# A change to a kernel

A Trainium2 kernel in Tile for eight cores. Each change is traced through the code before it is run; then its result is given, and at the end why.

## The inputs

From the reference program:

~~~python
kernel_name = 'mk_xattn_ffn_d2_seqx_r4_0dec0f'
~~~

The reference program's inputs, by name, type and shape, before any split over the cores:

~~~text
x: bfloat16 [4, 512, 512]
ctx_1024: bfloat16 [4, 512, 256]
L0_xattn_Wq: bfloat16 [128, 256]
L0_xattn_bq: bfloat16 [128]
L0_xattn_Wk: bfloat16 [128, 256]
L0_xattn_bk: bfloat16 [128]
L0_ffn_router_w: bfloat16 [512, 16]
L0_ffn_gate_w: bfloat16 [16, 512, 192]
L0_ffn_up_w: bfloat16 [16, 512, 192]
L0_ffn_down_w: bfloat16 [16, 192, 512]
L1_xattn_in_proj_w: bfloat16 [512, 256]
L1_xattn_conv_w: bfloat16 [512, 1, 4]
L1_xattn_conv_b: bfloat16 [512]
L1_xattn_x_proj_w: bfloat16 [48, 512]
L1_xattn_dt_proj_w: bfloat16 [512, 16]
L1_xattn_dt_proj_b: bfloat16 [512]
L1_xattn_A_log: bfloat16 [512, 16]
L1_xattn_D: bfloat16 [512]
L1_ffn_gate_w: bfloat16 [8, 512]
L1_ffn_w1: bfloat16 [8, 512, 2048]
L1_ffn_b1: bfloat16 [8, 2048]
L1_ffn_w2: bfloat16 [8, 2048, 512]
L1_ffn_b2: bfloat16 [8, 512]
~~~

## The kernel

This version passes the check below.

~~~python
import concourse.bass as bass
from concourse import mybir
from concourse.bass import RemoteDMATransfer
from concourse.libnrt import (
    PhysicalAddress,
    get_dma_mask_from_physical,
    logical_to_physical_core_id,
)
from concourse.masks import make_identity
FP32 = mybir.dt.float32
BF16 = mybir.dt.bfloat16
FP16 = mybir.dt.float16
U32 = mybir.dt.uint32
AF = mybir.ActivationFunctionType
ALU = mybir.AluOpType
AX = mybir.AxisListType
ET = mybir.EngineType
GROUP = [list(range(8))]
def input_shard_spec():
    bb = ("core_a", "core_b")
    return {
        "x": (bb, "hbm", None),
        "ctx_1024": (bb, None, None),
        "L1_xattn_dt_proj_w": ("hbm", None),
        "L1_xattn_dt_proj_b": ("hbm",),
        "L1_xattn_A_log": ("hbm", None),
        "L1_xattn_D": ("hbm",),
    }
def _phys(arm, rank):
    lg = arm.logical - arm.logical % 8 + rank
    return logical_to_physical_core_id(lg, arm.node_id_4, trn_type="TRN2")
def _engines(src, dst, taken, count):
    free = get_dma_mask_from_physical(src, dst) & ~taken
    mine = [e for e in range(16) if free >> e & 1][:count]
    assert len(mine) == count, (src, dst, hex(free))
    return sum(1 << e for e in mine)
def kernel(tc, ins, outs):
    nc = tc.nc
    out = outs[0]
    V, S, G, T = nc.vector, nc.scalar, nc.gpsimd, nc.tensor
    pid = nc.sync.partition_id()
    half = pid % 2
    own_row = nc.sync.snap(half * 256)
    oth_row = nc.sync.snap(256 - half * 256)
    from contextlib import ExitStack, nullcontext
    es = ExitStack()
    const = es.enter_context(tc.tile_pool(name="const", bufs=1))
    keep = es.enter_context(tc.tile_pool(name="keep", bufs=1))
    small = es.enter_context(tc.tile_pool(name="small", bufs=2))
    big = ExitStack()
    wpool = big.enter_context(tc.tile_pool(name="wpool", bufs=4))
    spool = big.enter_context(tc.tile_pool(name="spool", bufs=3))
    dpool = big.enter_context(tc.tile_pool(name="dpool", bufs=8))
    front = big.enter_context(tc.tile_pool(name="front", bufs=1))
    ps_mm = es.enter_context(tc.tile_pool(name="ps_mm", bufs=3, space=bass.MemoryType.PSUM))
    ps_tr = es.enter_context(tc.tile_pool(name="ps_tr", bufs=1, space=bass.MemoryType.PSUM))
    ps_acc = es.enter_context(tc.tile_pool(name="ps_acc", bufs=1, space=bass.MemoryType.PSUM))
    Gx = keep.tile([128, 4, 256], BF16, name="Gx")
    parts = keep.tile([1, 8, 8], FP32, name="parts")
    allo = [keep.tile([128, 8, w], BF16, name=f"allo{i}") for i, w in enumerate((512, 256, 256))]
    cc = es.enter_context(tc.collective(replica_groups=GROUP, shared_outs=[Gx[:], parts[:]] + [t[:] for t in allo], sems=5))
    gw, uw, dw = ins["L0_ffn_gate_w"], ins["L0_ffn_up_w"], ins["L0_ffn_down_w"]
    dwf = dw[:, :, :].rearrange("e f d -> (e f) d")
    def load_pair(j):
        gu = wpool.tile([128, 2, 2, 768], BF16, name="gu")
        nc.sync.dma_start(out=gu[:, 0, :, :], in_=gw[2 * j:2 * j + 2, :, :].rearrange("e (p k) f -> p e (k f)", k=4))
        nc.sync.dma_start(out=gu[:, 1, :, :], in_=uw[2 * j:2 * j + 2, :, :].rearrange("e (p k) f -> p e (k f)", k=4))
        dn = wpool.tile([128, 3, 512], BF16, name="dn")
        nc.sync.dma_start(out=dn[:], in_=dwf[384 * j:384 * j + 384, :].rearrange("(c p) d -> p c d", p=128))
        return gu, dn
    def transposes(tag, srcs, ident, dt):
        pool = ps_tr if tag == "trp" else (ps_mm if tag == "mm" else ps_acc)
        rows = srcs[0].shape[0]
        cols = srcs[0].shape[1]
        t = pool.tile([128, 1024 if dt != FP32 else 512], dt, name=tag, tag=tag)
        for i, s in enumerate(srcs):
            T.transpose(t[0:cols, i * rows:(i + 1) * rows], s, ident[0:rows, 0:rows])
        return t[0:cols, 0:len(srcs) * rows]
    front_order = tc.manual_schedule(engines={ET.PE, ET.Activation, ET.DVE, ET.SP})
    front_order.__enter__()
    idf = const.tile([128, 128], FP32, name="idf")
    make_identity(nc, idf[:])
    ctx_sb = front.tile([128, 4, 256], BF16, name="ctx_sb")
    inw = front.tile([128, 4, 256], BF16, name="inw")
    w_in = ins["L1_xattn_in_proj_w"]
    cw = const.tile([128, 4, 4], BF16, name="cw")
    w_cv = ins["L1_xattn_conv_w"]
    prm = front.tile([16, 128], BF16, name="prm")
    xpw = front.tile([48, 2, 256], BF16, name="xpw")
    w_xp = ins["L1_xattn_x_proj_w"]
    w_cb = ins["L1_xattn_conv_b"]
    dtw = const.tile([128, 2, 16], BF16, name="dtw")
    alog = const.tile([128, 2, 16], BF16, name="alog")
    wqk = front.tile([128, 2, 256], BF16, name="wqk")
    xs = front.tile([128, 2, 512], BF16, name="xs")
    rtw = const.tile([128, 4, 16], BF16, name="rtw")
    g8 = const.tile([8, 512], BF16, name="g8")
    b1a = const.tile([128, 128], BF16, name="b1a")
    b2a = const.tile([8, 512], BF16, name="b2a")
    with nc.allow_non_contiguous_dma(reason="small parameter loads"):
        nc.sync.dma_start(out=ctx_sb[:], in_=ins["ctx_1024"][:, :, :].rearrange("o (c p) d -> p (o c) d", p=128))
        nc.scalar.dma_start(out=wqk[:, 0, :], in_=ins["L0_xattn_Wq"][:, :])
        nc.scalar.dma_start(out=wqk[:, 1, :], in_=ins["L0_xattn_Wk"][:, :])
        nc.sync.dma_start(out=inw[:, 0:2, :], in_=w_in[bass.ds(own_row, 256), :].rearrange("(c p) d -> p c d", p=128))
        nc.sync.dma_start(out=inw[:, 2:4, :], in_=w_in[bass.ds(oth_row, 256), :].rearrange("(c p) d -> p c d", p=128))
        nc.scalar.dma_start(out=prm[8:9, :], in_=ins["L0_xattn_bq"][:].rearrange("(o p) -> o p", o=1))
        nc.scalar.dma_start(out=prm[9:10, :], in_=ins["L0_xattn_bk"][:].rearrange("(o p) -> o p", o=1))
        nc.sync.dma_start(out=cw[:, 0:2, :], in_=w_cv[bass.ds(own_row, 256), :, :].rearrange("(c p) o k -> p c (o k)", p=128))
        nc.sync.dma_start(out=cw[:, 2:4, :], in_=w_cv[bass.ds(oth_row, 256), :, :].rearrange("(c p) o k -> p c (o k)", p=128))
        nc.sync.dma_start(out=prm[0:2, :], in_=w_cb[bass.ds(own_row, 256)].rearrange("(c p) -> c p", p=128))
        nc.sync.dma_start(out=prm[2:4, :], in_=w_cb[bass.ds(oth_row, 256)].rearrange("(c p) -> c p", p=128))
        nc.scalar.dma_start(out=prm[4:6, :], in_=ins["L1_xattn_dt_proj_b"][:].rearrange("(c p) -> c p", p=128))
        nc.scalar.dma_start(out=prm[6:8, :], in_=ins["L1_xattn_D"][:].rearrange("(c p) -> c p", p=128))
        nc.sync.dma_start(out=xpw[:, 0, :], in_=w_xp[:, bass.ds(own_row, 256)])
        nc.sync.dma_start(out=xpw[:, 1, :], in_=w_xp[:, bass.ds(oth_row, 256)])
        nc.sync.dma_start(out=xs[:], in_=ins["x"][:, :, :].rearrange("o (m p) d -> p (o m) d", p=128))
        nc.sync.dma_start(out=dtw[:], in_=ins["L1_xattn_dt_proj_w"][:, :].rearrange("(c p) r -> p c r", p=128))
        nc.sync.dma_start(out=alog[:], in_=ins["L1_xattn_A_log"][:, :].rearrange("(c p) n -> p c n", p=128))
        nc.sync.dma_start(out=rtw[:], in_=ins["L0_ffn_router_w"][:, :].rearrange("(p k) e -> p k e", k=4))
    wts = [load_pair(0), load_pair(1)]
    S.preload_act_table_set("silu_and_others")
    warm = front.tile([128, 512], BF16, name="warm", tag="xdh")
    V.memset(warm[:], 0.0)
    idb = const.tile([128, 128], BF16, name="idb")
    V.tensor_copy(idb[:], idf[:])
    idh = const.tile([128, 128], FP16, name="idh")
    V.tensor_copy(idh[:], idf[:])
    xi = front.tile([128, 4, 516], FP16, name="xi")
    V.memset(xi[:, :, 0:4], 0.0)
    mhalf = const.tile([128, 2], FP32, name="mhalf")
    V.memset(mhalf[:], -0.5)
    epst = const.tile([128, 1], FP32, name="epst")
    V.memset(epst[:], 1e-5)
    ones = const.tile([128, 128], FP32, name="ones")
    V.memset(ones[:], 1.0)
    def mm_tile():
        return ps_mm.tile([128, 512], FP32, name="mm", tag="mm")
    def acc_tile(tag):
        return ps_acc.tile([128, 512], FP32, name=tag, tag=tag)
    pw = acc_tile("ya1")
    for i in range(7):
        T.matmul(pw[:], lhsT=warm[:, 0:128], rhs=warm[:], start=True, stop=True)
    def ln_stats(src):
        mv = small.tile([128, 2, 2], FP32, name="mv")
        for m in range(2):
            st = small.tile([128, 6], FP32, name="st")
            V.bn_stats(st[:], src[:, m, :])
            V.bn_aggr(mv[:, m, :], st[:])
        rstd = small.tile([128, 2], FP32, name="rstd")
        V.tensor_scalar(out=rstd[:], in0=mv[:, :, 1], scalar1=1e-5, scalar2=None, op0=ALU.add)
        G.tensor_tensor(out=rstd[:], in0=rstd[:], in1=mhalf[:], op=ALU.pow)
        nm = small.tile([128, 2], FP32, name="nm")
        V.scalar_tensor_tensor(out=nm[:], in0=mv[:, :, 0], scalar=-1.0, in1=rstd[:], op0=ALU.mult, op1=ALU.mult)
        return mv, rstd, nm
    ctxT = front.tile([128, 2, 512], BF16, name="ctxT")
    inT = front.tile([128, 2, 512], BF16, name="inT")
    tp = transposes("trp", [ctx_sb[:, c, k * 128:(k + 1) * 128] for k in range(2) for c in range(4)], idb, BF16)
    V.tensor_copy(ctxT[:].rearrange("p a b -> p (a b)"), tp)
    wqkT = front.tile([128, 2, 2, 128], BF16, name="wqkT")
    tp = transposes("acc1", [wqk[:, j, k * 128:(k + 1) * 128] for j in range(2) for k in range(2)], idb, BF16)
    V.tensor_copy(wqkT[:].rearrange("p a b c -> p (a b c)"), tp)
    tp = transposes("acc0", [inw[:, c, k * 128:(k + 1) * 128] for c in range(2) for k in range(2)], idb, BF16)
    V.tensor_copy(inT[:, :, 0:256].rearrange("p k (c f) -> p c k f", c=2), tp.rearrange("p (c k f) -> p c k f", c=2, k=2))
    tp = transposes("trp", [inw[:, c, k * 128:(k + 1) * 128] for c in range(2, 4) for k in range(2)], idb, BF16)
    V.tensor_copy(inT[:, :, 256:512].rearrange("p k (c f) -> p c k f", c=2), tp.rearrange("p (c k f) -> p c k f", c=2, k=2))
    diag = front.tile([128, 4, 4, 128], FP16, name="diag")
    for c in range(4):
        G.tensor_tensor(out=diag[:, c, :, :], in0=idf[:].rearrange("p (o f) -> p o f", o=1).broadcast_to([128, 4, 128]),
                        in1=cw[:, c, :].rearrange("p (k o) -> p k o", o=1).broadcast_to([128, 4, 128]), op=ALU.mult)
    qk = front.tile([128, 2, 512], FP32, name="qk")
    pq = [acc_tile(f"acc{1 - j}") for j in range(2)]
    for j in range(2):
        for k in range(2):
            T.matmul(pq[j][:], lhsT=wqkT[:, j, k, :], rhs=ctxT[:, k, :], start=(k == 0), stop=(k == 1))
    prmT = const.tile([128, 16], FP32, name="prmT")
    for c in range(4):
        p = mm_tile()
        for k in range(2):
            T.matmul(p[:], lhsT=inT[:, k, c * 128:(c + 1) * 128], rhs=ctxT[:, k, :], start=(k == 0), stop=(k == 1))
        if c % 2 == 0:
            S.copy(xi[:, c, 4:516], p[:])
        else:
            V.tensor_copy(xi[:, c, 4:516], p[:])
        if c == 1:
            tp = transposes("ya0", [prm[0:10, :]], idb, BF16)
            V.tensor_copy(prmT[:, 0:10], tp)
    cb, dtb, Df, bqk = prmT[:, 0:4], prmT[:, 4:6], prmT[:, 6:8], prmT[:, 8:10]
    V.tensor_scalar(out=qk[:, 0, :], in0=pq[0][:], scalar1=bqk[:, 0:1], scalar2=None, op0=ALU.add)
    S.activation(qk[:, 1, :], pq[1][:], AF.Identity, bias=bqk[:, 1:2])
    xpT = const.tile([128, 4, 48], BF16, name="xpT")
    tp = transposes("ya0", [xpw[:, c // 2, (c % 2) * 128:(c % 2 + 1) * 128] for c in range(4)], idb, BF16)
    V.tensor_copy(xpT[:].rearrange("p a b -> p (a b)"), tp)
    dtT = const.tile([16, 256], FP32, name="dtT")
    u = keep.tile([128, 4, 512], FP16, name="u")
    pes, negmax = [None] * 4, [None] * 4
    def energy(mt):
        p = acc_tile(("acc0", "acc1", "ya0", "ya1")[mt])
        T.matmul(p[:], lhsT=qk[:, 0, mt * 128:(mt + 1) * 128], rhs=qk[:, 1, :], start=True, stop=True)
        nmx = small.tile([128, 1], FP32, name=f"nmx{mt}")
        V.tensor_reduce(out=nmx[:], in_=p[:], axis=AX.X, op=ALU.max, negate=True)
        pes[mt], negmax[mt] = p, nmx
    PT = front.tile([128, 4, 512], FP16, name="PT")
    sums, probs = [None] * 4, [None] * 4
    def softmax_exp(mt):
        pe = front.tile([128, 512], FP16, name="pe", bufs=2)
        sm = small.tile([128, 1], FP32, name=f"sm{mt}")
        S.activation(pe[:], pes[mt][:], AF.Exp, bias=negmax[mt][:], accum_out=sm[:])
        sums[mt], probs[mt] = sm, pe
    def softmax_norm(mt):
        rs = small.tile([128, 1], FP32, name="rs")
        V.reciprocal(rs[:], sums[mt][:])
        ph = front.tile([128, 512], FP16, name="ph", bufs=2)
        V.tensor_scalar(out=ph[:], in0=probs[mt][:], scalar1=rs[:], scalar2=None, op0=ALU.mult)
        probs[mt] = ph
    def softmax_transpose(mt):
        t = transposes("trp" if mt % 2 == 0 else "mm", [probs[mt][:, k * 128:(k + 1) * 128] for k in range(4)], idh, FP16)
        src = t.rearrange("p (k j) -> p k j", k=4)
        if mt % 2 == 0:
            V.tensor_copy(PT[:, :, mt * 128:(mt + 1) * 128], src)
        else:
            S.copy(PT[:, :, mt * 128:(mt + 1) * 128], src)
    def warm_pe(n):
        for _ in range(n):
            T.matmul(acc_tile("acc0")[:], lhsT=idb[:], rhs=ctxT[:, 0, :], start=True, stop=True)
    xT = front.tile([128, 4, 256], BF16, name="xT", tag="ctx_sb")
    for c in range(4):
        p = mm_tile()
        for k in range(4):
            T.matmul(p[:], lhsT=diag[:, c, k, :], rhs=xi[:, c, 1 + k:513 + k], start=(k == 0), stop=(k == 3))
        S.activation(u[:, c, :], p[:], AF.Silu, bias=cb[:, c:c + 1])
        if c == 0:
            tp = transposes("trp", [dtw[:, k, :] for k in range(2)], idb, BF16)
            V.tensor_copy(dtT[:], tp)
        if c == 1:
            tp = transposes("trp", [xs[:, m, k * 128:(k + 1) * 128] for k in range(4) for m in range(2)], idb, BF16)
            V.tensor_copy(xT[:].rearrange("p a b -> p (a b)"), tp)
            mv1, rstd1, nm1 = ln_stats(xs)
            x1 = keep.tile([128, 2, 512], FP32, name="x1")
    S.preload_act_table_set("natural_log_exp_and_others")
    energy(0)
    pxd = mm_tile()
    for c in range(4):
        T.matmul(pxd[0:48, :], lhsT=xpT[:, c, :], rhs=u[:, c, :], start=(c == 0), stop=(c == 3))
    energy(1)
    xdf = front.tile([16, 512], FP32, name="xdf")
    S.copy(xdf[:], pxd[0:16, :])
    xdh = front.tile([48, 512], FP16, name="xdh", tag="xdh")
    V.tensor_copy(xdh[:], pxd[0:48, :])
    bc_dram = nc.dram_tensor("bc_scratch", [32, 512], FP16)
    nc.sync.dma_start(out=bc_dram[:, :], in_=xdh[16:48, :])
    BC = keep.tile([128, 2, 16, 512], FP16, name="BC")
    for n0, w in ((0, 2), (2, 2), (4, 4), (8, 4), (12, 4)):
        for j in range(2):
            nc.sync.dma_start(
                out=BC[:, j, n0:n0 + w, :].rearrange("p a b -> p (a b)"),
                in_=bc_dram[j * 16 + n0:j * 16 + n0 + w, :].rearrange("a b -> (a b)").rearrange("(o f) -> o f", o=1).broadcast_to([128, w * 512]),
            )
    wts += [load_pair(2), load_pair(3)]
    nc.sync.dma_start(out=g8[:], in_=ins["L1_ffn_gate_w"][:, :])
    nc.sync.dma_start(out=b1a[:], in_=ins["L1_ffn_b1"][:, :].rearrange("e (c p) -> (e c) p", p=128))
    nc.sync.dma_start(out=b2a[:], in_=ins["L1_ffn_b2"][:, :])
    dt = keep.tile([128, 2, 512], FP32, name="dt")
    du = keep.tile([128, 2, 512], BF16, name="du")
    Aneg = const.tile([128, 2, 16], FP32, name="Aneg")
    S.activation(Aneg[:], alog[:], AF.Exp)
    V.tensor_scalar(out=Aneg[:], in0=Aneg[:], scalar1=-1.0, scalar2=None, op0=ALU.mult)
    softmax_exp(0)
    softmax_exp(1)
    softmax_norm(0)
    softmax_norm(1)
    pd = [mm_tile() for _ in range(2)]
    for c in range(2):
        T.matmul(pd[c][:], lhsT=dtT[:, c * 128:(c + 1) * 128], rhs=xdf[:], start=True, stop=True)
    softmax_transpose(0)
    def softplus(c):
        ex = dpool.tile([128, 512], FP32, name="dA", tag="dA")
        S.activation(ex[:], pd[c][:], AF.Abs, bias=dtb[:, c:c + 1])
        rl = dpool.tile([128, 512], FP32, name="dA", tag="dA")
        S.activation(rl[:], pd[c][:], AF.Relu, bias=dtb[:, c:c + 1])
        S.activation(ex[:], ex[:], AF.Exp, scale=-1.0)
        lg = dpool.tile([128, 512], FP32, name="dA", tag="dA")
        S.activation(lg[:], ex[:], AF.Ln, bias=1.0)
        return ex, rl, lg
    def softplus_fix(c, ex, rl, lg, mid=None):
        t1 = front.tile([128, 512], FP32, name="t1", tag=("xi", "diag")[c])
        E = V if c == 0 else G
        E.tensor_scalar(out=t1[:], in0=ex[:], scalar1=-0.5, scalar2=1.0, op0=ALU.mult, op1=ALU.add)
        E.tensor_tensor(out=t1[:], in0=t1[:], in1=ex[:], op=ALU.mult)
        if mid:
            mid()
        mk = front.tile([128, 512], mybir.dt.uint8, name="mk")
        V.tensor_scalar(out=mk[:], in0=ex[:], scalar1=2.0 ** -9, scalar2=None, op0=ALU.is_lt)
        V.copy_predicated(lg[:], mk[:], t1[:])
        E.tensor_tensor(out=dt[:, c, :], in0=rl[:], in1=lg[:], op=ALU.add)
        E.tensor_tensor(out=du[:, c, :], in0=dt[:, c, :], in1=u[:, c, :], op=ALU.mult)
    sp0 = softplus(0)
    energy(2)
    energy(3)
    softmax_transpose(1)
    softmax_exp(2)
    softmax_exp(3)
    warm_pe(5)
    sp1 = softplus(1)
    def mid():
        softmax_norm(2)
        softmax_norm(3)
        softmax_transpose(2)
        softmax_transpose(3)
    softplus_fix(0, *sp0, mid=mid)
    for m in range(2):
        S.activation(x1[:, m, :], xs[:, m, :], AF.Identity, bias=nm1[:, m:m + 1])
    softplus_fix(1, *sp1)
    mv2 = small.tile([128, 2, 2], FP32, name="mv")
    rstd2 = small.tile([128, 2], FP32, name="rstd")
    nm2 = small.tile([128, 2], FP32, name="nm")
    x2n = front.tile([128, 2, 512], FP16, name="x2n", tag="inw")
    x2T = keep.tile([128, 4, 256], FP16, name="x2T")
    for m in range(2):
        p = mm_tile()
        for k in range(4):
            T.matmul(p[:], lhsT=xT[:, k, m * 128:(m + 1) * 128], rhs=PT[:, k, :], start=(k == 0), stop=(k == 3))
        V.scalar_tensor_tensor(out=x1[:, m, :], in0=p[:], scalar=rstd1[:, m:m + 1], in1=x1[:, m, :], op0=ALU.mult, op1=ALU.add)
        st = small.tile([128, 6], FP32, name="st")
        V.bn_stats(st[:], x1[:, m, :])
        V.bn_aggr(mv2[:, m, :], st[:])
        S.activation(rstd2[:, m:m + 1], mv2[:, m, 1:2], AF.Ln, bias=epst[:])
        S.activation(rstd2[:, m:m + 1], rstd2[:, m:m + 1], AF.Exp, scale=-0.5)
    acc = [acc_tile(f"acc{m}") for m in range(2)]
    for m in range(2):
        T.matmul(acc[m][:], lhsT=idf[:], rhs=x1[:, m, :], start=True, stop=False)
    for m in range(2):
        V.scalar_tensor_tensor(out=nm2[:, m:m + 1], in0=mv2[:, m, 0:1], scalar=-1.0, in1=rstd2[:, m:m + 1], op0=ALU.mult, op1=ALU.mult)
        V.tensor_scalar(out=x2n[:, m, :], in0=x1[:, m, :], scalar1=rstd2[:, m:m + 1], scalar2=nm2[:, m:m + 1], op0=ALU.mult, op1=ALU.add)
        t = transposes("trp" if m == 0 else "mm", [x2n[:, m, :].rearrange("p (q k) -> p k q", k=4)[:, k, :] for k in range(4)], idh, FP16)
        if m == 0:
            S.copy(x2T[:, :, 0:128], t.rearrange("p (k q) -> p k q", k=4))
        else:
            V.tensor_copy(x2T[:, :, 128:256], t.rearrange("p (k q) -> p k q", k=4))
    comb = keep.tile([128, 2, 16], FP32, name="comb")
    plg = mm_tile()
    t8 = small.tile([128, 2, 8], FP32, name="t8")
    nmr = small.tile([128, 2], FP32, name="nmr")
    den = small.tile([128, 2], FP32, name="den")
    es_ = small.tile([128, 2, 16], FP32, name="es_")
    lgr = small.tile([128, 2, 16], FP32, name="lgr")
    for m in range(2):
        for k in range(4):
            T.matmul(plg[:, m * 16:(m + 1) * 16], lhsT=x2T[:, k, m * 128:(m + 1) * 128], rhs=rtw[:, k, :], start=(k == 0), stop=(k == 3))
    V.tensor_copy(lgr[:].rearrange("p m e -> p (m e)"), plg[:, 0:32])
    for m in range(2):
        V.max(t8[:, m, :], lgr[:, m, :])
    V.tensor_scalar(out=nmr[:], in0=t8[:, :, 0], scalar1=-1.0, scalar2=None, op0=ALU.mult)
    for m in range(2):
        S.activation(es_[:, m, :], lgr[:, m, :], AF.Exp, bias=nmr[:, m:m + 1])
    for m in range(2):
        V.scalar_tensor_tensor(out=es_[:, m, :], in0=lgr[:, m, :], scalar=t8[:, m, 1:2], in1=es_[:, m, :], op0=ALU.is_ge, op1=ALU.mult)
    V.tensor_reduce(out=den[:], in_=es_[:], axis=AX.X, op=ALU.add)
    V.reciprocal(den[:], den[:])
    for m in range(2):
        routed = V.tensor_scalar(out=comb[:, m, :], in0=es_[:, m, :], scalar1=den[:, m:m + 1], scalar2=0.5, op0=ALU.mult, op1=ALU.mult)
    front_order.__exit__(None, None, None)
    ya = [ps_acc.tile([128, 512], FP32, name=f"ya{m}", tag=f"ya{m}") for m in range(2)]
    class Pair:
        def __init__(self, j):
            self.j = j
            self.gu, self.dn = wts[j] if j < 4 else load_pair(j)
            self.hh = spool.tile([128, 2, 384], BF16, name="hh", bufs=2)
            self.p = [[None, None], [None, None]]
            self.th, self.uc, self.s1 = [None] * 2, [None] * 2, [None] * 2
        def up(self, m, w):
            p = self.p[m][w] = mm_tile()
            for k in range(4):
                T.matmul(p[:, 0:384], lhsT=x2T[:, k, m * 128:(m + 1) * 128],
                         rhs=self.gu[:, w, :, k * 192:(k + 1) * 192], start=(k == 0), stop=(k == 3))
        def tanh(self, m):
            self.th[m] = spool.tile([128, 384], FP32, name="th", bufs=2)
            tanhs[:] = [S.activation(self.th[m][:], self.p[m][0][:, 0:384], AF.Tanh, scale=0.5)]
        def weigh(self, m):
            self.uc[m] = spool.tile([128, 384], BF16, name="uc", bufs=2)
            for e in range(2):
                S.activation(self.uc[m][:, e * 192:(e + 1) * 192], self.p[m][1][:, e * 192:(e + 1) * 192], AF.Copy,
                             scale=comb[:, m, 2 * self.j + e:2 * self.j + e + 1])
        def gate(self, m):
            self.s1[m] = spool.tile([128, 384], BF16, name="s1", bufs=2)
            V.scalar_tensor_tensor(out=self.s1[m][:], in0=self.th[m][:], scalar=1.0, in1=self.p[m][0][:, 0:384], op0=ALU.add, op1=ALU.mult)
        def product(self, m):
            V.tensor_tensor(out=self.hh[:, m, :], in0=self.s1[m][:], in1=self.uc[m][:], op=ALU.mult)
        def transpose(self):
            self.t = transposes("trp", [self.hh[:, m, c * 128:(c + 1) * 128] for m in range(2) for c in range(3)], idb, BF16)
        def copy(self):
            self.hT = spool.tile([128, 768], BF16, name="hT", bufs=2)
            S.copy(self.hT[:], self.t)
        def down(self):
            for c, m in [(c, m) for c in range(3) for m in range(2)] if self.j < 7 else [(c, m) for m in range(2) for c in range(3)]:
                T.matmul(acc[m][:], lhsT=self.hT[:, (m * 3 + c) * 128:(m * 3 + c + 1) * 128], rhs=self.dn[:, c, :],
                         start=False, stop=(self.j == 7 and c == 2))
    diagD = const.tile([128, 2, 128], FP16, name="diagD")
    for c in range(2):
        V.tensor_scalar(out=diagD[:, c, :], in0=idf[:], scalar1=Df[:, c:c + 1], scalar2=None, op0=ALU.mult)
    exps, tanhs = [], []
    pool_units = {(1, 1), (3, 1), (5, 0), (7, 0), (5, 1), (6, 1)}
    class Unit:
        def __init__(self, q, c):
            self.q, self.c, self.n, self.dA = q, c, 2 * q, [None] * 2
        def inp(self):
            c, n = self.c, self.n
            if n == 0:
                T.matmul(ya[c][:], lhsT=diagD[:, c, :], rhs=u[:, c, :], start=True, stop=False)
            self.db = spool.tile([128, 2, 512], BF16, name="db")
            if (self.q, c) == (0, 0):
                for i in range(2):
                    G.tensor_tensor(out=self.db[:, i, :], in0=du[:, c, :], in1=BC[:, 0, n + i, :], op=ALU.mult)
            else:
                G.tensor_tensor(out=self.db[:], in0=du[:, c:c + 1, :].broadcast_to([128, 2, 512]), in1=BC[:, 0, n:n + 2, :], op=ALU.mult)
        def exp(self, i):
            self.dA[i] = dpool.tile([128, 512], FP32, name="dA", tag="dA")
            exps[:] = [S.activation(self.dA[i][:], dt[:, self.c, :], AF.Exp, scale=Aneg[:, self.c, self.n + i:self.n + i + 1])]
        def scan(self, i):
            if i == 0:
                self.hs = spool.tile([128, 2, 512], BF16, name="hs", bufs=3)
            V.tensor_tensor_scan(self.hs[:, i, :], self.dA[i][:], self.db[:, i, :], 0.0, ALU.mult, ALU.add)
        def out(self):
            self.hc = spool.tile([128, 2, 512], BF16, name="hc", bufs=3)
            (G if (self.q, self.c) in pool_units else V).tensor_tensor(out=self.hc[:], in0=self.hs[:], in1=BC[:, 1, self.n:self.n + 2, :], op=ALU.mult)
        def sum(self):
            for i in range(2):
                T.matmul(ya[self.c][:], lhsT=idb[:], rhs=self.hc[:, i, :], start=False, stop=(self.n + i == 15))
    units = [(0, 0), (1, 0), (0, 1), (2, 0), (1, 1), (3, 0), (2, 1), (3, 1)] + [(q, c) for c in range(2) for q in range(4, 8)]
    units = [Unit(q, c) for q, c in units]
    for un in units[:2]:
        un.inp()
        for i in range(2):
            un.exp(i)
            un.scan(i)
        un.out()
        un.sum()
    rest = units[2:]
    AHEAD = 5
    with tc.issue_after(routed.ins), tc.manual_schedule(engines={ET.PE, ET.Activation, ET.DVE}):
        pairs = []
        sums = []
        scans = [(un, i) for un in rest for i in range(2)]
        done = issued = 0
        def issue_exp():
            nonlocal issued
            if issued < len(scans):
                un, i = scans[issued]
                if i == 0:
                    un.inp()
                un.exp(i)
                issued += 1
        outs_ = []
        def scan_next():
            nonlocal done
            if done == len(scans):
                return
            un, k = scans[done]
            un.scan(k)
            done += 1
            while outs_:
                v = outs_.pop(0)
                v.out()
                sums.append((t + (3 if (v.q, v.c) in pool_units else 1), v))
            if k == 1:
                outs_.append(un)
        for _ in range(AHEAD):
            issue_exp()
        for t in range(18):
            j, m = divmod(t, 2)
            if t < 16:
                if m == 0:
                    pairs.append(Pair(j))
                pairs[j].up(m, 0)
                pairs[j].tanh(m)
            if m == 1 and j >= 1:
                pairs[j - 1].down()
            if t < 16:
                pairs[j].up(m, 1)
            if 1 <= t <= 16:
                pairs[(t - 1) // 2].gate((t - 1) % 2)
            if t < 16:
                scan_next()
                pairs[j].weigh(m)
            if 1 <= t <= 16:
                pairs[(t - 1) // 2].product((t - 1) % 2)
            if m == 0 and 2 <= t <= 16:
                pairs[j - 1].transpose()
                pairs[j - 1].copy()
            issue_exp()
            while sums and sums[0][0] <= t:
                sums.pop(0)[1].sum()
            if t >= 16 or t % 2 == 1 or t in (0, 8):
                scan_next()
                issue_exp()
        while done < len(scans):
            scan_next()
        for v in outs_:
            v.out()
            sums.append((t, v))
        assert done == issued == len(scans)
        for _, un in sums:
            un.sum()
    with tc.issue_after(exps[0].ins), tc.issue_after(tanhs[0].ins):
        S.preload_act_table_set("silu_and_others")
    sz = front.tile([128, 2, 512], FP32, name="sz", tag="qk")
    x2 = keep.tile([128, 2, 512], FP32, name="x1", tag="x1")
    Pz = keep.tile([128, 2, 2, 256], BF16, name="Pz")
    for m in range(2):
        S.copy(x2[:, m, :], acc[m][:])
    mv3 = small.tile([128, 2, 2], FP32, name="mv")
    rstd3 = small.tile([128, 2], FP32, name="rstd")
    nm3 = small.tile([128, 2], FP32, name="nm")
    for m in range(2):
        st = small.tile([128, 6], FP32, name="st")
        V.bn_stats(st[:], acc[m][:])
        V.bn_aggr(mv3[:, m, :], st[:])
        V.tensor_scalar(out=rstd3[:, m:m + 1], in0=mv3[:, m, 1:2], scalar1=1e-5, scalar2=None, op0=ALU.add)
        G.tensor_tensor(out=rstd3[:, m:m + 1], in0=rstd3[:, m:m + 1], in1=mhalf[:, 0:1], op=ALU.pow)
    for m in range(2):
        V.scalar_tensor_tensor(out=nm3[:, m:m + 1], in0=mv3[:, m, 0:1], scalar=-1.0, in1=rstd3[:, m:m + 1], op0=ALU.mult, op1=ALU.mult)
        zs = S.activation(sz[:, m, :], acc[m][:], AF.Silu, scale=rstd3[:, m:m + 1], bias=nm3[:, m:m + 1])
        V.tensor_tensor(out=Pz[:, :, m, :], in0=ya[m][:].rearrange("p (a b) -> p a b", a=2),
                        in1=sz[:, m, :].rearrange("p (a b) -> p a b", a=2), op=ALU.mult)
    with tc.issue_after(zs.ins):
        S.preload_act_table_set("gelu_apprx_tanh_and_others")
    big.close()
    if True:
        for arm in tc.SwitchCoreId([ET.Pool], n=512):
            r = arm.logical % 8
            h = r % 2
            ps = _phys(arm, r)
            taken = 0
            tr = []
            for q in (r, r ^ 1):
                pd = _phys(arm, q)
                mask = _engines(ps, pd, taken, 8)
                taken |= mask
                pa = PhysicalAddress.from_phys(pd, node_id=arm.node_id_4)
                tr.append(RemoteDMATransfer(
                    dma_engine_mask=mask,
                    srcs=[Pz[:, q % 2, :, :]],
                    dsts=[bass.Dst(Gx[:, 2 * h:2 * h + 2, :], rid=pa.rid, pnc=pa.pnc, write_sem=cc.sems[0].sem)],
                ))
            cc.remote_dma_fused(tr)
        cc.wait_inc(cc.sems[0], 16, acquire=[Gx[:]])
    gT = const.tile([128, 4, 8], BF16, name="gT")
    V.tensor_copy(gT[:].rearrange("p a b -> p (a b)"), transposes("mm", [g8[:, k * 128:(k + 1) * 128] for k in range(4)], idb, BF16))
    b1T = const.tile([128, 128], FP32, name="b1T")
    V.tensor_copy(b1T[:], transposes("mm", [b1a[:]], idb, BF16))
    x3 = keep.tile([128, 2, 512], FP32, name="x3", tag="dt")
    mv4 = small.tile([128, 2, 2], FP32, name="mv")
    rstd4 = small.tile([128, 2], FP32, name="rstd")
    nm4 = small.tile([128, 2], FP32, name="nm")
    x4n = keep.tile([128, 2, 512], FP16, name="x4n")
    x4T = keep.tile([128, 4, 256], FP16, name="x4T")
    px = [mm_tile() for m in range(2)]
    plg4 = acc_tile("acc0")
    for m in range(2):
        T.matmul(px[m][:], lhsT=idf[:], rhs=x2[:, m, :], start=True, stop=False)
    for m in range(2):
        for c in range(4):
            T.matmul(px[m][:, c * 128:(c + 1) * 128], lhsT=Gx[:, c, m * 128:(m + 1) * 128], rhs=idb[:], start=False, stop=(c == 3))
        st = small.tile([128, 6], FP32, name="st")
        V.bn_stats(st[:], px[m][:])
        V.bn_aggr(mv4[:, m, :], st[:])
        V.tensor_scalar(out=rstd4[:, m:m + 1], in0=mv4[:, m, 1:2], scalar1=1e-5, scalar2=None, op0=ALU.add)
        G.tensor_tensor(out=rstd4[:, m:m + 1], in0=rstd4[:, m:m + 1], in1=mhalf[:, 0:1], op=ALU.pow)
    for m in range(2):
        V.scalar_tensor_tensor(out=nm4[:, m:m + 1], in0=mv4[:, m, 0:1], scalar=-1.0, in1=rstd4[:, m:m + 1], op0=ALU.mult, op1=ALU.mult)
        if m == 0:
            S.activation(x4n[:, m, :], px[m][:], AF.Identity, scale=rstd4[:, m:m + 1], bias=nm4[:, m:m + 1])
        else:
            V.tensor_scalar(out=x4n[:, m, :], in0=px[m][:], scalar1=rstd4[:, m:m + 1], scalar2=nm4[:, m:m + 1], op0=ALU.mult, op1=ALU.add)
        t = transposes("trp" if m == 0 else "acc1", [x4n[:, m, k * 128:(k + 1) * 128] for k in range(4)], idh, FP16)
        if m == 0:
            S.copy(x4T[:, :, 0:128], t.rearrange("p (k q) -> p k q", k=4))
        else:
            V.tensor_copy(x4T[:, :, 128:256], t.rearrange("p (k q) -> p k q", k=4))
        for k in range(4):
            T.matmul(plg4[:, m * 8:(m + 1) * 8], lhsT=x4T[:, k, m * 128:(m + 1) * 128], rhs=gT[:, k, :], start=(k == 0), stop=(k == 3))
    for m in range(2):
        S.copy(x3[:, m, :], px[m][:])
    lgt = keep.tile([128, 2, 8], FP32, name="lgt")
    V.tensor_copy(lgt[:].rearrange("p m e -> p (m e)"), plg4[:, 0:16])
    psum_l = acc_tile("ya0")
    for m in range(2):
        T.matmul(psum_l[0:1, 0:8], lhsT=ones[:, 0:1], rhs=lgt[:, m, :], start=(m == 0), stop=(m == 1))
    part = keep.tile([1, 8], FP32, name="part")
    V.tensor_copy(part[:], psum_l[0:1, 0:8])
    if True:
        cc.remote_dma_broadcast_einops(parts[:], part[:], remote_sem=cc.sems[1], repeat="R p c -> S p R c")
        cc.wait_inc(cc.sems[1], 16, acquire=[parts[:]])
    pb = acc_tile("ya1")
    sel = []
    pbm = T.matmul(pb[:, 0:64], lhsT=ones[0:1, :], rhs=parts[:].rearrange("p r e -> p (r e)"), start=True, stop=True)
    tot = small.tile([128, 8], FP32, name="tot")
    V.tensor_reduce(out=tot[:], in_=pb[:, 0:64].rearrange("p (r e) -> p e r", r=8), axis=AX.X, op=ALU.add)
    top = small.tile([128, 8], FP32, name="top")
    V.max(top[:], tot[:])
    idx = small.tile([128, 8], U32, name="idx")
    V.max_index(idx[:], top[:], tot[:])
    fp = ExitStack()
    fw = fp.enter_context(tc.tile_pool(name="fw", bufs=2))
    fh = fp.enter_context(tc.tile_pool(name="fh", bufs=2))
    W1, W2 = ins["L1_ffn_w1"], ins["L1_ffn_w2"]
    w1s = [fw.tile([128, 4, 2048], BF16, name="w1t") for _ in range(2)]
    w2s = [fw.tile([128, 16, 512], BF16, name="w2t") for _ in range(2)]
    for i in range(2):
        sel.append(nc.sync.value_load(idx[0:1, i:i + 1], min_val=0, max_val=7))
        src = W1[bass.ds(sel[i], 1), :, :].rearrange("o (k p) f -> p (o k) f", p=128)
        for lo, hi in ((0, 256), (256, 512), (512, 1024), (1024, 1536), (1536, 2048)) if i == 0 else ((0, 1024), (1024, 2048)):
            nc.sync.dma_start(out=w1s[i][:, :, lo:hi], in_=src[:, :, lo:hi])
    for i in range(2):
        src = W2[bass.ds(sel[i], 1), :, :].rearrange("o (c p) d -> p (o c) d", p=128)
        for q in range(4):
            nc.sync.dma_start(out=w2s[i][:, q * 4:(q + 1) * 4, :], in_=src[:, q * 4:(q + 1) * 4, :])
    pw2 = acc_tile("acc0")
    with tc.issue_after(pbm.ins):
        for i in range(9):
            T.matmul(pw2[:], lhsT=idh[:], rhs=x4n[:, 0, :], start=True, stop=True)
    rw = keep.tile([128, 2, 2], FP32, name="rw")
    ls, b1f, b2l = [], [], []
    for i in range(2):
        oh = small.tile([128, 8], FP32, name="oh")
        V.tensor_scalar(out=oh[:], in0=tot[:], scalar1=top[:, i:i + 1], scalar2=None, op0=ALU.is_equal)
        bm = small.tile([128, 16, 8], FP32, name="bm")
        V.tensor_tensor(out=bm[:], in0=b1T[:].rearrange("p (e c) -> p c e", e=8),
                        in1=oh[:].rearrange("p (o e) -> p o e", o=1).broadcast_to([128, 16, 8]), op=ALU.mult)
        b1i = small.tile([128, 16], FP32, name=f"b1f{i}")
        V.tensor_reduce(out=b1i[:], in_=bm[:], axis=AX.X, op=ALU.add)
        b1f.append(b1i)
        po = ps_mm.tile([128, 512], FP32, name="mm", tag="mm")
        T.transpose(po[0:8, 0:128], oh[:], idf[:])
        bl = small.tile([8, 128], BF16, name=f"b2l{i}")
        V.tensor_copy(bl[:], po[0:8, 0:128])
        b2l.append(bl)
        lsi = small.tile([128, 2, 8], FP32, name=f"lsi{i}")
        for m in range(2):
            V.tensor_tensor(out=lsi[:, m, :], in0=lgt[:, m, :], in1=oh[:], op=ALU.mult)
        li = small.tile([128, 2], FP32, name=f"li{i}")
        V.tensor_reduce(out=li[:], in_=lsi[:], axis=AX.X, op=ALU.add)
        ls.append(li)
    df = small.tile([128, 2], FP32, name="df")
    V.tensor_tensor(out=df[:], in0=ls[0][:], in1=ls[1][:], op=ALU.subtract)
    th = small.tile([128, 2], FP32, name="th2")
    S.activation(th[:], df[:], AF.Tanh, scale=0.5)
    V.tensor_scalar(out=rw[:, 0, :], in0=th[:], scalar1=0.5, scalar2=0.5, op0=ALU.mult, op1=ALU.add)
    V.tensor_scalar(out=rw[:, 1, :], in0=th[:], scalar1=-0.5, scalar2=0.5, op0=ALU.mult, op1=ALU.add)
    hs_ = []
    for i in range(2):
        h = fh.tile([128, 16, 256], BF16, name="h")
        for f in range(16):
            p = ps_mm.tile([128, 512], FP32, name="mm", tag="mm")
            for k in range(4):
                T.matmul(p[:, 0:256], lhsT=w1s[i][:, k, f * 128:(f + 1) * 128], rhs=x4T[:, k, :], start=(k == 0), stop=(k == 3))
            S.activation(h[:, f, :], p[:, 0:256], AF.Gelu_apprx_tanh, bias=b1f[i][:, f:f + 1])
        hs_.append(h)
    ov = out[:, :, :].rearrange("b (h m p) f -> p (b h) m f", p=128, m=2)
    for g, (m, lo, w) in enumerate(((0, 0, 512), (1, 0, 256), (1, 256, 256))):
        fin = keep.tile([128, w], BF16, name=f"fin{g}")
        prev = x3[:, m, lo:lo + w]
        for i in range(2):
            y = ps_mm.tile([128, 512], FP32, name="mm", tag="mm")
            T.matmul(y[:, 0:w], lhsT=b2l[i][:], rhs=b2a[:, lo:lo + w], start=True, stop=False)
            for f in range(16):
                T.matmul(y[:, 0:w], lhsT=hs_[i][:, f, m * 128:(m + 1) * 128], rhs=w2s[i][:, f, lo:lo + w], start=False, stop=(f == 15))
            if i == 0:
                o = fh.tile([128, 512], FP32, name="o1")
                dst = o[:, 0:w]
            else:
                dst = fin[:]
            V.scalar_tensor_tensor(out=dst, in0=y[:, 0:w], scalar=rw[:, i, m:m + 1], in1=prev, op0=ALU.mult, op1=ALU.add)
            prev = dst
        for arm in tc.SwitchCoreId([ET.Pool, ET.SP], n=512):
            r = arm.logical % 8
            ps = _phys(arm, r)
            pd = _phys(arm, 0)
            cnt = 8
            if r != 0:
                pa = PhysicalAddress.from_phys(pd, node_id=arm.node_id_4)
                cc.remote_dma_fused([RemoteDMATransfer(
                    dma_engine_mask=_engines(ps, pd, 0, cnt), srcs=[fin[:]],
                    dsts=[bass.Dst(allo[g][:, r, :], rid=pa.rid, pnc=pa.pnc, write_sem=cc.sems[2 + g].sem)])])
            else:
                nc.sync.dma_start(out=ov[:, 0, m, lo:lo + w], in_=fin[:])
                cc.wait_inc(cc.sems[2 + g], 7 * cnt, acquire=[allo[g][:]])
                nc.sync.dma_start(out=ov[:, 1:8, m, lo:lo + w], in_=allo[g][:, 1:8, :])
    fp.close()
    es.close()
~~~

## The check

Each version is built for the chip and then run in the instruction-level simulator with its race detector on. The run must end, and the outputs must be finite and agree with the reference within bounds. A version can fail by a data race, a semaphore race, a deadlock, NaN or inf, wrong values, a read of memory that it has not written, or a refusal by the build. The simulator fills memory that was never written with NaN and refuses most reads of bytes that still belong to an earlier tile. Tile gives a tile its slot at its first write; tiles of one tag take their slots in the order in which the code first writes them, while other ready work may be reordered; a deadlock over slots is found when the kernel is built.

## Change 1, to the kernel above

~~~diff
--- before.py
+++ after.py
@@ -219,9 +219,10 @@
             V.tensor_copy(PT[:, :, mt * 128:(mt + 1) * 128], src)
         else:
             S.copy(PT[:, :, mt * 128:(mt + 1) * 128], src)
-    def warm_pe(n):
+    def warm_pe(n, bank=None):
+        p = bank or acc_tile("acc0")
         for _ in range(n):
-            T.matmul(acc_tile("acc0")[:], lhsT=idb[:], rhs=ctxT[:, 0, :], start=True, stop=True)
+            T.matmul(p[:], lhsT=idb[:], rhs=ctxT[:, 0, :], start=True, stop=True)
     xT = front.tile([128, 4, 256], BF16, name="xT", tag="ctx_sb")
     for c in range(4):
         p = mm_tile()
@@ -328,6 +329,7 @@
     acc = [acc_tile(f"acc{m}") for m in range(2)]
     for m in range(2):
         T.matmul(acc[m][:], lhsT=idf[:], rhs=x1[:, m, :], start=True, stop=False)
+    warm_pe(7, mm_tile())
     for m in range(2):
         V.scalar_tensor_tensor(out=nm2[:, m:m + 1], in0=mv2[:, m, 0:1], scalar=-1.0, in1=rstd2[:, m:m + 1], op0=ALU.mult, op1=ALU.mult)
         V.tensor_scalar(out=x2n[:, m, :], in0=x1[:, m, :], scalar1=rstd2[:, m:m + 1], scalar2=nm2[:, m:m + 1], op0=ALU.mult, op1=ALU.add)
@@ -427,14 +429,14 @@
                 T.matmul(ya[self.c][:], lhsT=idb[:], rhs=self.hc[:, i, :], start=False, stop=(self.n + i == 15))
     units = [(0, 0), (1, 0), (0, 1), (2, 0), (1, 1), (3, 0), (2, 1), (3, 1)] + [(q, c) for c in range(2) for q in range(4, 8)]
     units = [Unit(q, c) for q, c in units]
-    for un in units[:2]:
+    for un in units[:1]:
         un.inp()
         for i in range(2):
             un.exp(i)
             un.scan(i)
         un.out()
         un.sum()
-    rest = units[2:]
+    rest = units[1:]
     AHEAD = 5
     with tc.issue_after(routed.ins), tc.manual_schedule(engines={ET.PE, ET.Activation, ET.DVE}):
         pairs = []
@@ -460,7 +462,7 @@
             while outs_:
                 v = outs_.pop(0)
                 v.out()
-                sums.append((t + (3 if (v.q, v.c) in pool_units else 1), v))
+                sums.append((t + (2 if (v.q, v.c) in pool_units else 1), v))
             if k == 1:
                 outs_.append(un)
         for _ in range(AHEAD):
@@ -472,6 +474,8 @@
                     pairs.append(Pair(j))
                 pairs[j].up(m, 0)
                 pairs[j].tanh(m)
+                if t == 1:
+                    warm_pe(7, ps_tr.tile([128, 512], FP32, name="trp", tag="trp"))
             if m == 1 and j >= 1:
                 pairs[j - 1].down()
             if t < 16:
@@ -489,7 +493,7 @@
             issue_exp()
             while sums and sums[0][0] <= t:
                 sums.pop(0)[1].sum()
-            if t >= 16 or t % 2 == 1 or t in (0, 8):
+            if t >= 16 or t % 2 == 1 or t in (4, 8, 12):
                 scan_next()
                 issue_exp()
         while done < len(scans):
~~~

### Trace

**Step 1. The hunks in order.**
- `warm_pe(n, bank=None)`: one PSUM tile per call instead of one per matmul. The tile is the caller's, or one of tag `acc0`.
- `warm_pe(7, mm_tile())`, after the identity matmuls into `acc`: seven matmuls into a new `mm` tile.
- `units[:1]` and `rest = units[1:]`: unit (1,0) moves into the loop. This touches tags `db`, `dA`, `hs`, `hc` and the bank `ya0`.
- Pool delay 3 becomes 2: the sums of `hc` are issued one trip earlier.
- `if t == 1: warm_pe(7, ps_tr.tile([128, 512], FP32, name="trp", tag="trp"))`: a new tile in the single `trp` slot.
- `t in (0, 8)` becomes `(4, 8, 12)`: the scans move between trips.

**Step 2. The old call `warm_pe(5)`.** It now creates one `acc0` tile at the call. The slot's last holder is energy(0), read by its `tensor_reduce` and by `softmax_exp(0)`, both written earlier. The next holder is `acc[0]`. Five `start=True, stop=True` matmuls overwrite one bank, and nobody reads it. `acc[0]` begins with `start=True`, so no residue enters it.

Does `bank or` evaluate correctly? With None it makes the `acc0` tile. With a tile it returns the tile if that object is truthy. The tile class is not printed; an ordinary Python object is truthy, and no printed line suggests otherwise.

**Step 3. Operands of the new matmuls.** `idb[:]` is [128,128] BF16. `ctxT[:, 0, :]` is [128,512] BF16 and is filled by one `tensor_copy` over the whole tile, long before. Could `ctxT` have lost its bytes by t = 1? The front tags reused are `xdh`, `ctx_sb`, `inw`, `xi`, `diag` and `qk`. `ctxT` has its own tag, and `big.close()` comes after the loop. The output is 512 fp32, exactly one 2 KiB bank, which is the matmul limit the Trainium skill's PSUM page gives.

**Step 4. The `mm` slot in the front.** The pool has three slots. The later `mm` tiles are pd0, pd1, transpose 1, transpose 3, p(m=0), p(m=1), warm, transpose of x2n m=1, and `plg`.
- Warm follows transpose 3 in the ring. That tile is released by `S.copy(PT...)`, which p(m=0) already needs through `PT`.
- The x2n transpose takes p(m=0)'s slot, released by the `scalar_tensor_tensor` into `x1`.
- `plg` takes p(m=1)'s slot, released the same way, before `bn_stats`.

Each wait points to an instruction written earlier on ACT or DVE, so PE in its fixed order cannot close a cycle. `acc` holds open groups in `acc0` and `acc1`. The Trainium skill's PSUM page says a first matmul clears the bits of its own bank and written quadrants only. Warm lies in another bank, so the `x1` seeds survive.

**Step 5. The `trp` slot at t = 1.** The previous holder is the x2n m=0 transpose, read by `S.copy(x2T[:, :, 0:128]...)`, which precedes. The next is `pairs[0].transpose()` at t = 2, later on PE. There is one slot, so does anything between need it? At t = 1 the remaining PE work is `up(1,1)` and possibly sums, in `mm` and `ya`. The slot frees as soon as the seven matmuls finish. FP32 [128,512] and BF16 [128,1024] are both 2 KiB, so the slot size is unchanged. The transpose overwrites, so it does not add to warm's values.

**Step 6. Counting the scans.** `rest` has 15 units, hence 30 scans. The trips give 16 regular, 8 odd extras, 3 at t = 4, 8, 12, and 2 at t = 16, 17: 29. `while done < len(scans)` adds the thirtieth.

Issues: 5 ahead, then one after each scan, stopping at 30. By t = 15 there are 27 scans and 30 issued. A scan never outruns its exp, and the assertion `done == issued == len(scans)` holds.

**Step 7. `db`, `dA` and `hs` slots.** Exp index 5+j is written after scan j. Unit k's `inp` (index 2k) follows scan 2k-5, the last scan of unit k-3, so the three `db` slots fit exactly. For k = 2 the predecessor is the early unit (0,0), already scanned.

`dA` has 8 slots: index 5+j needs scan j-3, already written. The first five displace softplus tiles whose readers precede.

`hs` has 3: scan 2k needs the output of unit k-3, written at scan 2k-4. All point backward.

**Step 8. `hc` and the shorter delay.** Name the rest units R0 to R14; the Pool ones are R3, R6, R8, R10, R12, R13.

Outputs are written at t = 1, 3, 4, 5, 6, 7, 8, 9, 11, 12, 13, 14, 15, 17 for R0 to R13, and after the loop for R14. Sums come at t = 2, 4, 5, 7, 7, 8, 10, 10, 13, 13, 15, 15, 17, and after the loop for R13 and R14.

With three slots, each output needs the sum three units back:
- First: R3 (t = 5) needs R0 (t = 2).
- Middle: R8 (t = 11) needs R5 (t = 8), and R11 (t = 14) needs R8 (t = 13).
- Last: R12 (t = 15) needs R9 (t = 13), R13 (t = 17) needs R10 (t = 15), and R14 needs R11 (t = 15).

Every needed sum is written first, so no DVE instruction waits for a PE instruction behind it. A sum two trips after a Pool output may stall PE, but `self.hc` is tracked, so PE waits rather than reads early.

**Step 9. `ya` accumulation.** `ya0` starts in unit (0,0)'s `inp` with `diagD`. R0's sum, now at t = 2, adds to it. `ya1` starts in R1's `inp`, among the five issued ahead, and its first sum is R1's at t = 4. The queue is first in, first out, so (7,0) and (7,1) come last for their banks and `stop` lands correctly. Every unit is summed once.

**Step 10. Neighbours.** `up` takes two `mm` tiles per trip, as `weigh` and `gate` release them; warm at t = 1 takes none. `issue_after(routed.ins)` now also holds R0's scans on DVE behind `routed`, whose inputs do not depend on R0. The closure reads `t` only inside trips or after the last, when it is 17.

**Step 11. Weighing.** No fault was found. The riskiest new access is the t = 1 warm-up in the single `trp` slot. It is closed by `S.copy(x2T[:, :, 0:128]...)` written before it and by `pairs[j - 1].transpose()` first written at t = 2 on the same engine. The next risk is the `hc` ring, closed by the counts in step 8. What remains is the unprinted truthiness of a tile. The forecast is that the version passes.

Verdict before the run: it passes the check (chance of passing: 88 in 100).

### Result

The version passed the check.

## Why change 1 passed

A near version deadlocked:

~~~text
concourse.bass_interp.DeadlockException: Deadlock detected!
Tile hc_1142 (needed by I-1143, InstTensorTensor from kernel.py::426) is waiting for a slot of tag 'hc' (without tag= or offset=, a tile's tag is its name) of pool 'spool' (bufs=3); all of that tag's slots are held by hc_1024, hc_1063, hc_1107.
If the tiles on a line above must be live at the same time, raise bufs= for their tag or give some of them another tag.
Core 0, ins I-1147, InstTensorTensor from kernel.py::389 deadlocked waiting for instruction I-1143, InstTensorTensor from kernel.py::426 to start in instruction I-1147
[cut]
~~~

From that version to this one:

~~~diff
--- before.py
+++ after.py
@@ -463,5 +463,5 @@
                 v = outs_.pop(0)
                 v.out()
-                sums.append((t + (3 if (v.q, v.c) in pool_units else 1), v))
+                sums.append((t + (2 if (v.q, v.c) in pool_units else 1), v))
             if k == 1:
                 outs_.append(un)
~~~

The tightest place is the three-slot `hc` ring at trip 14. The regular `scan_next()` there first writes the output of (4,1), which needs the slot of (5,0), three units earlier. (5,0)'s output is written in trip 11 and it is in `pool_units`. With `t + (2 if ...` its sum is due at 13, written before trip 14.

With 3 it is due at 14. In that trip `scan_next()` and `product` are written first, then `transpose`, and only then the sums. DVE would stop at the output. PE would stop at the transpose, which needs that product, so PE could not reach the sum that frees the slot. The near message fits. `hc_1142` lacks a slot while `hc_1024`, `hc_1063` and `hc_1107` hold all three, likely (5,0), (6,0) and (7,0). I-1147, likely the product, waits for I-1143 to start. The deciding rule comes from the message and the code's fixed engine order.

The first kernel also used 3. There `units[2:]` and `t in (0, 8)` put (5,0)'s output in trip 9, its sum at 12 and (4,1)'s output in the later half of trip 13. The other outputs of this version also find the needed sum written earlier.

On a chip. No chip run of this version is shown, and a pass in the simulator leaves that open.

The trace in hindsight. Step 8 decided it: its output and sum trips recount correctly, including "R11 (t = 14) needs R8 (t = 13)", the pair that the near version broke. Step 3 is false in its list "The front tags reused are `xdh`, `ctx_sb`, `inw`, `xi`, `diag` and `qk`": `pe`, `ph` and `mk` are also reused by name. `ctxT` is still not among them. Step 7's `dA` rule "index 5+j needs scan j-3" fails at j = 0: the two `softplus` calls write six `dA` tiles, so index 5 displaces the sixth of them and not a scanned tile; its readers also precede. Step 11 ranks the `trp` warm-up above the `hc` ring, although the near run shows that the ring is where one trip of delay decides. The truthiness doubt of step 2, which rested on an unprinted class, is settled as far as the simulator goes, since the version passed.

To carry over. When a software-pipelined loop on fixed engine orders changes its scan schedule or the delay of a slot's last reader, list for every tile the trip and the place within the trip of its write and of the read that frees its slot. Here, with three `hc` slots, the freeing sum had to be written before the output three units later wherever PE would otherwise first meet a `transpose` that needs a product written behind that output, counting that sums come after the regular scan of a trip.
